# A change to a kernel

A Trainium2 kernel in raw Bass. Each change is traced through the code before it is run; then its result is given, and at the end why.

## The inputs

From the reference program:

~~~python
kernel_name = 'mk_adaln_attn_ffn_d1_seqx_r8_b8c92d'
~~~

The reference program's inputs, by name, type and shape:

~~~text
x: float32 [128, 32, 512]
cond_128: float32 [128, 128]
fside_S_0: float32 [32]
L0_cond_W0: float32 [128, 128]
L0_cond_b0: float32 [128]
L0_cond_W1: float32 [128, 128]
L0_cond_b1: float32 [128]
L0_cond_W2: float32 [128, 8]
L0_cond_b2: float32 [8]
L0_cond_weight: float32 [8, 32, 32, 1]
L0_cond_bias_k: float32 [8, 32]
L0_attn_in_proj_w: float32 [10304, 512]
L0_attn_conv_weight: float32 [6144, 4]
L0_attn_conv_bias: float32 [6144]
L0_attn_dt_bias: float32 [64]
L0_attn_A_log: float32 [64]
L0_attn_D: float32 [64]
L0_attn_norm_weight: float32 [4096]
L0_attn_out_proj_w: float32 [512, 4096]
L0_cond2_weight: float32 [32, 8, 9]
L0_cond2_c_weight: float32 [32, 128]
L0_ffn_qweight: int32 [8, 512, 16]
L0_ffn_lut4: float32 [512, 16]
L0_ffn_lut8: float32 [512, 256]
L0_ffn_bias: float32 [512]
~~~

## The kernel

This version passes the check below. Parts that the changes do not touch are left out, as marked.

~~~python
from contextlib import ExitStack
import concourse.bass as bass
from concourse import mybir
F32 = mybir.dt.float32
# ... lines 5 to 10 stand in the diff
ds = bass.ds
P = 128
NB, L, DM = 128, 32, 512
TOK = NB * L
BLK = 512
NBLK = TOK // BLK
TT = BLK // P
BT = P // L
KC = DM // P
H, HP, NS, G = 64, 64, 128, 8
INNER = H * HP
GN = G * NS
CONV = INNER + 2 * GN
HG = H // G
GI = INNER // G
CT = GI // P
# ... lines 27 to 30 left out
OT = DM // P
NIT = G * NBLK
# ... lines 33 to 45 left out
NCV = 2 + CT
NPJ_ALL = NCV + CT
NWC = NCV + CT + KC
SEGB = TT * HG * L // 512
NSTAGE = 4
# ... lines 51 to 55 left out
RAW_AT = TOP - 4 * (TOK + 2 * TT * DM)
WT_BYTES = 4 * NPJ_ALL * 2 * DM
HT_BYTES = 4 * 2 * KC * BLK
W4_AT = 0
X2P_AT = W4_AT + 4 * OT * DM
X2_AT = X2P_AT + 4 * (BLK // L) * MW
CTX_AT = X2_AT + 4 * TT * DM
# ... lines 63 to 66 left out
class Places:
    def __init__(self, nc, at, end):
        self.nc, self.at, self.end = nc, at, end
    def take(self, name, shape, dt=F32):
        self.at = (self.at + 31) // 32 * 32
        t = self.nc.alloc_sbuf_tensor_at(name, shape, dt, offset=self.at)
# ... lines 73 to 88 left out
def weight_rows(a, n, g):
    if n >= NPJ_ALL:
        return a["L0_attn_out_proj_w"].rearrange("(m r) i -> r m i", r=R)[n - NPJ_ALL, :, ds(g * GI, GI)]
    first = ([2 * INNER + g * NS, 2 * INNER + GN + g * NS] + [INNER + g * GI + c * P for c in range(CT)]
             + [g * GI + c * P for c in range(CT)])
    return a["L0_attn_in_proj_w"][ds(first[n], P), :]
def mix_part(nc, a, sh, ctx):
    def sem(name):
        return ctx.enter_context(nc.semaphore(name))
# ... lines 98 to 122 left out
    bits = Places(nc, sh.wot_at, sh.wnext_at).take("bits", [P, 8, OT, DM], U8)
    w4 = Places(nc, sh.wnext_at, sh.wnext_at + 4 * OT * DM).take("w4", [P, OT, DM])
    ht = [Places(nc, sh.gy_at, sh.gy_at + HT_BYTES).take("ht_out", [P, 2, KC, BLK], F32R), sh.ht]
    over_segr = Places(nc, sh.segr_at, sh.segr_at + 4 * 2 * TT * HG * L)
    leaf = [over_segr.take(f"leaf4_{n}", [P, DM]) for n in range(3)]
    sp_e = over_segr.take("sp_e", [P, 2 * TT * H])
    raw = [nc.alloc_sbuf_tensor_at(f"raw{n}", [P, DM], F32, offset=TOP + 4 * DM * (2 * n + 1)) for n in range(NPJ_ALL)]
    turned = Places(nc, sh.wnext_at + 8 * DM, sh.wnext_at + 16 * DM).take("turned", [P, 2, L // 2, L])
# ... lines 131 to 133 left out
    wdt_t = over_dtx.take("wdt_t", [P, 2, KC, H], F32R)
# ... lines 135 to 140 left out
    wdt = Places(nc, sh.segr_at + 12 * DM, sh.segr_at + 16 * DM).take("wdt", [H, DM])
    aggb_row = Places(nc, sh.acc_at, sh.acc_at + 16 * BLK).take("aggb_row", [2, 4 * BLK], F32R)
    p_mlp, p_wdt = sh.bank[4:6]
    p_h = sh.bank[2:4] + sh.bank[0:2]
    p_agg = sh.bank[0:2]
    p_dt = sh.bank[6:8]
# ... lines 147 to 185 left out
    sh.s_mixed = s_lo
    sh.s_turned = s_wps
    def block_at(place):
        return (place + 1) % NBLK
    def raw_chunk(n):
        if n < NPJ_ALL:
            return raw[n][:, :]
        return sh.stage[n - NPJ_ALL][:, :]
# ... lines 194 to 213 left out
    def sync_part(sp):
# ... lines 215 to 221 left out
        def load_x(j, u):
            sp.dma_start(xb[u][:, :, :], x_blk[ds(j, 1)].rearrange("o p t d -> p (o t) d")).then_inc(s_x[u], 16)
        for n in range(5):
            sp.dma_start(raw_chunk(n), weight_rows(a, n, 0)).then_inc(s_rawin[n], 16)
        for u in range(2):
            sp.sem_inc(s_hst[u], 16)
        load_x(block_at(0), 0)
        for n in (5, 6):
            sp.dma_start(raw_chunk(n), weight_rows(a, n, 0)).then_inc(s_rawin[n], 16)
        load_x(block_at(1), 1)
        for n in (7, 8, 9):
            sp.dma_start(raw_chunk(n), weight_rows(a, n, 0)).then_inc(s_rawin[n], 16)
# ... lines 234 to 244 left out
        for n in range(NPJ_ALL, NWC):
            sp.dma_start(raw_chunk(n), weight_rows(a, n, 0)).then_inc(s_rawin[n], 16)
        for j in range(NBLK):
            u = j % 2
            if j < NBLK - 2:
                sp.wait_ge(s_hp, KC * (j + 1))
# ... lines 251 to 258 left out
            sp.wait_ge(s_lo, KC * (j + 1) + KC)
# ... lines 260 to 265 left out
    def gpsimd_part(pool):
        pool.memset(sh.ident[:, :], 0.0).then_inc(s_const, 1)
# ... lines 268 to 297 left out
    def tensor_part(pe):
        def turn(n):
# ... lines 300 to 315 left out
        pe.transpose(p_mlp[:, NB:NB + L], cw[:, :], sh.ident[0:L, 0:L]).then_inc(s_pe, 1)
# ... lines 317 to 332 left out
        pe.transpose(p_agg[0][0:NEXP, 0:NB], att[:, :], sh.ident[:, :]).then_inc(s_pe, 1)
# ... lines 334 to 345 left out
        def bias_row(j, k, last=False):
            if not last:
                pe.wait_ge(s_lo, KC * j + k + 1)
# ... lines 349 to 358 left out
        def dt_block(j):
            u = j % 2
            pe.wait_ge(s_lo, KC * (j + 1) + KC)
# ... lines 362 to 446 left out
    def scalar_part(act):
# ... lines 448 to 454 left out
        def weight_high(n):
            act.wait_ge(s_wps, n + 1)
            dst, src = high_of(n)
            act.activation(dst, src, ACT.Copy).then_inc(s_whi, 1)
# ... lines 459 to 478 left out
        act.activation(sh.mask_gtr[:, :], sh.mask_gt[:, :], ACT.Copy).then_inc(s_neg, 1)
# ... lines 480 to 496 left out
        def high(j, k):
            if k == 0:
                act.wait_ge(s_hst[j % 2], 16 * (j // 2) + 16)
            act.wait_ge(s_hp, KC * j + k + 1)
            act.activation(ht[j % 2][:, 0, k, :], p_h[k][:, :], ACT.Copy).then_inc(s_hi, 1)
        def low_plane(b):
            act.activation(sh.low_bits[:, b, :, :].rearrange("p t (w k s) -> p t w k s", s=8, k=4), by_position(bits[:, b, :, :]),
                           ACT.Copy).then_inc(s_plane, 1)
        for jj in range(NBLK // 2):
# ... lines 506 to 519 left out
            else:
                act.wait_ge(s_pe, 9)
                act.activation(wdt_t[:, 0, :, :].rearrange("p k h -> p (k h)"), p_wdt[:, 0:KC * H], ACT.Copy).then_inc(s_act, 1)
# ... lines 523 to 542 left out
            if jj == 2:
                act.wait_ge(s_bits, 4)
                act.activation(sh.hi[:, :, :].rearrange("p t (w k s) -> p t w k s", s=8, k=4), by_position(bits[:, 4, :, :]),
                               ACT.Copy).then_inc(s_plane, 1)
# ... lines 547 to 560 left out
    def vector_part(dve):
# ... lines 562 to 585 left out
        dve.sem_inc(s_lo, KC)
# ... lines 587 to 603 left out
        dve.tensor_tensor(aggb[:, 1, :], p_mlp[:, 208:208 + L], aggb[:, 0, :].bitcast(F32), ALU.subtract).then_inc(s_dve, 1)
        dve.wait_ge(s_side, 16)
        dve.tensor_tensor(ctxb[:, :], p_h[0][:, 0:L], side[:, :], ALU.add).then_inc(s_dve, 1)
        def weight_low(n):
            dve.wait_ge(s_whi, n + 1)
            (dst, ready), (hi, src) = low_of(n), high_of(n)
            dve.tensor_tensor(dst, src, hi.bitcast(F32), ALU.subtract).then_inc(ready, 16)
# ... lines 611 to 613 left out
        for u in range(2):
            ins = dve.transpose(turned[:, u, :, :].rearrange("p o t -> p (o t)"), p_agg[u][:, :])
# ... lines 616 to 631 left out
        def low_part(j, k):
            dve.wait_ge(s_hi, KC * j + k + 1)
            dve.tensor_tensor(ht[j % 2][:, 1, k, :], p_h[k][:, :], ht[j % 2][:, 0, k, :].bitcast(F32), ALU.subtract).then_inc(s_lo, 1)
        for k in range(KC):
            low_part(0, k)
        dve.wait_ge(s_act, 4)
        dve.tensor_tensor(wdt_t[:, 1, :, :].rearrange("p k h -> p (k h)"), p_wdt[:, 0:KC * H],
                          wdt_t[:, 0, :, :].rearrange("p k h -> p (k h)").bitcast(F32), ALU.subtract).then_inc(s_dve, 1)
# ... lines 640 to 657 left out
        def decode(jj):
# ... lines 659 to 668 left out
            def next_low(n):
                place = 2 * KC + 6 * jj + n
                low_part(place // KC, place % KC)
                if place in (3 * KC + 2, 5 * KC + 2, 7 * KC + 3):
                    softplus(place // KC // 2 - 1)
# ... lines 674 to 684 left out
            next_low(0)
            join(1, la, lb, 2)
            pair(3, ld)
            next_low(1)
# ... lines 689 to 691 left out
            next_low(2)
# ... lines 693 to 695 left out
            elif jj == OT - 1:
                next_low(3)
            pair(6, lc, 9)
            join(1, lb, ld, 8)
            if jj < OT - 1:
                next_low(3)
            pair(7, ld, 11)
            next_low(4)
            if jj == OT - 1:
                next_low(5)
# ... lines 706 to 710 left out
            if jj < OT - 1:
                next_low(5)
# ... lines 713 to 725 left out
def attend_part(nc, a, sh, ctx):
    def sem(name):
        return ctx.enter_context(nc.semaphore(name))
    place = Places(nc, next_place(nc), RAW_AT)
    sb = place.take
    sh.stage_at = place.at
    stage = [sb(f"stage{n}", [P, DM]) for n in range(NSTAGE)]
    wt, ht, acc = sh.wt, sh.ht, sh.acc
    sh.wot_at = place.at
    wot = sb("wot", [P, 2, CT, DM], F32R)
    sh.wnext_at = place.at
    wnext = sb("wnext", [P, 2, 2, DM], F32R)
    cvw = sb("cvw", [P, NCV, TAPS])
    cvb = sb("cvb", [P, NCV])
# ... lines 740 to 742 left out
    adt = sb("adt", [P, TT, HG])
    adts = sb("adts", [P, 2, TT * HG], F32R)
    rv = sb("rv", [P, TT])
    r = sb("r", [P, TT])
    here = sb("here", [P, DM], U8)
    warm = sb("warm", [P, 1])
    ssum = sb("ssum", [P, TT])
    gy_at = sh.gy_at = place.skip_to_line_of(sh.wot_at)
    gy = sb("gy", [P, CT, 2, BLK], F32R)
    sh.segr_at = place.skip_to_line_of(sh.mask_gtr_at)
    segr = sb("segr", [P, 2, TT * HG, L], F32R)
    decay = y[:, CT // 2:, :].rearrange("p c n -> p (c n)").rearrange("p (t h l) -> p t h l", t=TT, h=HG)
    sh.cbm_at = place.at
    sb("qw_room", [P, TT, P])
# ... lines 757 to 771 stand in the diff
    s_wt = [sem(f"s2_wt{n}") for n in range(NCV + CT)]
    s_wot = sem("s2_wot")
    sh.s_wt, sh.s_wot = s_wt, s_wot
# ... lines 775 to 777 left out
    s_accin = sem("s2_accin")
    s_xin = [sem(f"s2_xin{t}") for t in range(TT)]
    s_accst = sh.s_accst
# ... lines 781 to 787 left out
    s_segr = sem("s2_segr")
# ... lines 789 to 795 left out
    s_step = sem("s2_dt_spread")
    s_stepped = sem("s2_decay_times_dt")
# ... lines 798 to 800 left out
    s_u = sem("s2_u")
    s_uhi = sem("s2_uhi")
# ... lines 803 to 814 left out
    NPJ = NCV + CT
    cw = a["L0_attn_conv_weight"]
    cb = a["L0_attn_conv_bias"].rearrange("(c o) -> c o", o=1)
    d_v = a["L0_attn_D"].rearrange("(g c u) -> u g c", g=G, u=2)
    nw_v = a["L0_attn_norm_weight"].rearrange("(g c p) -> g p c", g=G, p=P)
    def load_conv_params(g, queue):
        for lo, n, c0 in ((0, 1, INNER + g * NS), (1, 1, INNER + GN + g * NS), (2, CT, g * GI)):
            queue.dma_start(cvw[:, lo:lo + n, :], cw[ds(c0, n * P), :].rearrange("(c p) k -> p c k", p=P)).then_inc(s_cvp, 16)
            queue.dma_start(cvb[:, lo:lo + n], cb[ds(c0, n * P), :].rearrange("(c p) o -> p (c o)", p=P)).then_inc(s_cvp, 16)
    def first_params(sp):
        sp.sem_inc(s_accst, 16)
        sp.sem_inc(s_ht, 16)
        load_conv_params(0, sp)
        load_d_norm(0, sp)
    sh.first_params = first_params
    def load_d_norm(g, queue):
        for u in range(2):
            queue.dma_start(dsk[u * HP:(u + 1) * HP, :], d_v[u, ds(g, 1), :].to_broadcast([HP, CT])).then_inc(s_dnp, 16)
        queue.dma_start(nw[:, :], nw_v[ds(g, 1)].rearrange("o p c -> p (o c)")).then_inc(s_dnp, 16)
    def sync_part(sp):
# ... lines 835 to 863 stand in the diff
            if over:
                sp.wait_ge(s_proj, NPJ * it + 7)
                sp.dma_start(sh.w4_nat[:, :, :].rearrange("p t i -> p (t i)"), sh.w4_d).then_inc(sh.s_w, 16)
# ... lines 867 to 869 left out
                    for s in range(R):
                        sp.dma_start(sh.x2p0[s * L:(s + 1) * L, bs, 1:1 + P], x2p_v[0, s, :, bs, :]).then_inc(sh.s_x2p[0][h], 16)
                sp.dma_start(sh.x2_0[:, :, :, :].rearrange("p t r m -> p t (r m)"), acc_v[0]).then_inc(sh.s_x2[0], 16)
# ... lines 873 to 883 stand in the diff
                    sp.dma_start(z[:, t, :], x_v[j, :, t, :]).then_inc(s_xin[t], 16)
            if over:
                sp.dma_start(sh.ctx_all[:, :], sh.ctxb_d.rearrange("b o -> (b o)").partition_broadcast(P)).then_inc(sh.s_par, 16)
# ... lines 887 to 893 stand in the diff
                load_d_norm(nxt, sp)
                sp.wait_ge(s_out, TT * (it + 1))
                for k in range(KC):
                    sp.dma_start(wot[:, :, :, k * P:(k + 1) * P].rearrange("p a c n -> p (a c) n").bitcast(F32),
                                 sh.wt_d[ds(g, 1), NPJ + k].rearrange("o p (a n) -> p (o a) n", n=P)).then_inc(s_wot, 16)
            sp.wait_ge(s_acc, TT * it + 2 * TT)
            sp.dma_start(acc_v[j], acc[:, :, :]).then_inc(s_accst, 16)
        sp.sem_inc(s_nst, 32)
        sp.wait_ge(sh.s_turned, NWC)
        for j in range(NBLK):
            step(0, j, False, first=True)
        with sp.Fori(1, G - 1) as g:
            for j in range(NBLK):
                step(g, j, False)
        for j in range(NBLK):
# ... lines 909 to 914 stand in the diff
                pool.wait_ge(s_adt, 4 * it + 3 + half)
                pool.wait_ge(s_seg, SEGB * it + SEGB)
                pool.tensor_tensor(segr[:, half, :, :], adts[:, half, :].bitcast(F32).unsqueeze(2).to_broadcast([P, TT * HG, L]),
                                   sh.mask_le[:, :].unsqueeze(1).to_broadcast([P, TT * HG, L]), ALU.mult).then_inc(s_segr, 1)
            pool.wait_ge(s_m, SEGB * it + SEGB)
            pool.sem_inc(s_stepgo, 1)
            pool.tensor_tensor(step_of[:, :, :, :], sh.dt[:, ds(TT * j, TT), ds(HG * g, HG)].unsqueeze(3).to_broadcast([P, TT, HG, L]),
                               sh.mask_le[:, :].unsqueeze(1).unsqueeze(1).to_broadcast([P, TT, HG, L]), ALU.mult).then_inc(s_step, 1)
        def decay_products(g, j):
            it = NBLK * g + j
            pool.wait_ge(s_step, it + 1)
            for q in range(SEGB):
                tiles = slice(q * TT // SEGB, (q + 1) * TT // SEGB)
                pool.wait_ge(s_exp, SEGB * it + q + 1)
                pool.tensor_tensor(decay[:, tiles, :, :], decay[:, tiles, :, :], step_of[:, tiles, :, :], ALU.mult).then_inc(s_stepped, 1)
# ... lines 930 to 933 left out
        pool.wait_ge(s_segr, 4)
# ... lines 935 to 937 left out
        for n, (base, step, cm) in enumerate(((0, -CG, 1), (CG - 1, CG, -1))):
# ... lines 939 to 941 left out
        pool.wait_ge(sh.s_cbn, 16 * R * (L // CG))
        pool.wait_ge(sh.s_mask, 4)
        decay_products(0, 0)
# ... lines 945 to 953 stand in the diff
                for r_out in range(R):
                    k = R * q + s - r_out
                    if 0 <= k < KW:
                        pool.tensor_tensor(sh.cbq[rows, q, r_out, :].rearrange("p (g o) -> p g o", o=CG),
                                           sh.cbn[rows, :, k].unsqueeze(1).to_broadcast([L, L // CG, CG]), same,
# ... lines 959 to 977 stand in the diff
        pool.memset(sh.x2p0[:, :, 0:1], 0.0).then_inc(sh.s_halo, 1)
# ... lines 979 to 985 stand in the diff
                pb = bank[PROJ_BANK[n]]
                for q, (l, rr) in enumerate(PASSES):
                    for k in range(KC):
                        ins = pe.matmul(pb[:, :], wt[:, n, l, k, :], ht[:, rr, k, :],
                                        start=(q == 0 and k == 0), stop=(q == 2 and k == KC - 1))
                ins.then_inc(s_proj, 1)
            def turn_x(t):
                for c in range(CT):
                    ins = pe.transpose(bank[XT[t]][:, c * P:(c + 1) * P], xc[:, 2 + c, t * P:(t + 1) * P], sh.ident[:, :])
# ... lines 995 to 1004 left out
            def sum_segments():
                pe.wait_ge(s_segr, 2 * it + 4)
                pe.wait_ge(s_acc, TT * it + TT)
                for q in range(SEGB):
                    for half in range(2):
                        ins = pe.matmul(bank[SEG[q]][:, :], sh.mask_gtr[:, :],
                                        segr[:, half, q * 2 * HG:(q + 1) * 2 * HG, :].rearrange("p h l -> p (h l)"),
# ... lines 1012 to 1014 left out
            for n in range(NCV):
                if n == 0:
                    pe.wait_ge(s_y, CT * it + CT)
                elif n >= 3:
                    pe.wait_ge(s_conv, NCV * it + n - 2)
                project(n)
                if n == NCV - 3:
                    sum_segments()
            for c in range(CT - 2):
                pe.wait_ge(s_conv, NCV * it + 4 + c)
                project(NCV + c)
            pe.wait_ge(s_wot, 16 * KC * g + 16 * KC)
            pe.wait_ge(s_silu, NCV * it + 2)
            pe.wait_ge(s_rv, it + 1)
            for t in range(TT):
                for b in range(BT):
                    cols = slice(t * P + b * L, t * P + (b + 1) * L)
                    ins = pe.matmul(bank[CB][b * L:(b + 1) * L, t * L:(t + 1) * L], xc[:, 0, cols], xc[:, 1, cols],
                                    start=True, stop=True)
            ins.then_inc(s_cb, 1)
            pe.wait_ge(s_silu, NCV * it + NCV)
            pe.wait_ge(s_exp, SEGB * it + SEGB)
# ... lines 1037 to 1039 left out
            project(NCV + CT - 2)
            pe.wait_ge(s_m, SEGB * it + 2 * SEGB)
            pe.wait_ge(s_dtx, TT * it + TT)
            pe.wait_ge(s_z, CT * it + CT + 2)
            pe.wait_ge(s_conv, NCV * it + NCV)
# ... lines 1045 to 1055 stand in the diff
                    pe.wait_ge(s_y, CT * it + 2 * CT)
                    pe.wait_ge(s_sqsum, (CT - 1) * (it + 1))
                    for t in range(TT):
                        ins = pe.transpose(bank[SSQ][:, t * P:(t + 1) * P], y[:, 0, t * P:(t + 1) * P], sh.ident[:, :])
                    ins.then_inc(s_sqturn, 1)
                pe.wait_ge(s_ulo, CT * it + c + 1)
# ... lines 1062 to 1079 stand in the diff
        pe.wait_ge(sh.s_x2p[0][0], 16 * R)
# ... lines 1081 to 1087 stand in the diff
                act.activation(xc[:, n, :], xc[:, n, :], ACT.Silu).then_inc(s_silu, 1)
            def gate(c):
                act.wait_ge(s_proj, NPJ * it + NCV + c + 1)
                act.activation(z[:, c, :], bank[PROJ_BANK[NCV + c]][:, :], ACT.Silu).then_inc(s_z, 1)
            def skip(c):
                act.activation(xc[:, 2 + c, :], xc[:, 2 + c, :], ACT.Copy, scale=dsk[:, c:c + 1]).then_inc(s_skip, 1)
            def high(c):
                act.wait_ge(s_u, CT * it + c + 1)
                act.activation(gy[:, c, 0, :], z[:, c, :], ACT.Copy).then_inc(s_uhi, 1)
            def square(c):
                act.activation(y[:, c, :], y[:, c, :], ACT.Square).then_inc(s_sq, 1)
            def tap(n):
                act.wait_ge(s_proj, NPJ * it + n + 1)
                if n == 0:
                    act.wait_ge(s_cvp, 16 * NCP * g + 16 * NCP)
# ... lines 1103 to 1114 stand in the diff
            for q in range(SEGB):
                act.wait_ge(s_seg, SEGB * it + SEGB + q + 1)
                act.activation(decay[:, 2 * q:2 * q + 2, :, :].rearrange("p t h l -> p (t h l)"),
                               bank[SEG[q]][:, :], ACT.Exp).then_inc(s_exp, 1)
# ... lines 1119 to 1124 stand in the diff
            gate(1)
            for t in range(TT):
                act.wait_ge(s_xt, TT * it + t + 1)
                act.activation(dtx[:, t, :], bank[XT[t]][:, :], ACT.Copy).then_inc(s_dtx, 1)
            act.wait_ge(s_dnp, 16 * NDP * g + 16 * NDP)
            skip(0)
            skip(1)
# ... lines 1132 to 1144 stand in the diff
            square(3)
            act.wait_ge(s_sqturn, it + 1)
            act.wait_ge(s_rv, it + 1)
# ... lines 1148 to 1154 stand in the diff
            attend(G - 1, j, False)
    def vector_part(dve):
        lut8 = sh.lut8[:, :, :].rearrange("p t c -> p (t c)").bitcast(I32)
        la, lb, lc, ld = (x[:, :] for x in leaf)
        def attend(wt_tile, gl, j, prepare, first=False):
            g = G // OT * wt_tile + gl
# ... lines 1161 to 1163 left out
            def pair(n, dst, done):
                w8_step(done)
                dve.tensor_scalar(dst.bitcast(I32), sh.mask0[:, wt_tile, :], lut8[:, ds(NLOW * it + 2 * n + 1, 1)],
                                  lut8[:, ds(NLOW * it + 2 * n, 1)], ALU.bitwise_and, ALU.bitwise_xor).then_inc(s_w8, 1)
            def join(b, dst, src, done=None):
                if done is not None:
                    w8_step(done)
                    dve.sem_inc(s_w8go, 1)
                dve.copy_predicated(dst, sh.low_bits[:, b, wt_tile, :], src).then_inc(s_w8, 1)
            def find_here(done):
                w8_step(done)
                dve.tensor_scalar(here[:, :], sh.hi[:, wt_tile, :], sh.code_no[:, ds(NBLK * gl + j, 1)], None,
                                  ALU.is_equal).then_inc(s_w8, 1)
            dve.wait_ge(s_segr, 2 * it + 2)
            dve.tensor_tensor(adt[:, :, :], sh.dt[:, ds(TT * j, TT), ds(HG * g, HG)],
                              sh.neg_a[:, ds(HG * g, HG)].unsqueeze(1).to_broadcast([P, TT, HG]), ALU.mult).then_inc(s_adt, 1)
# ... lines 1180 to 1185 left out
            dve.tensor_tensor(adts[:, 1, :], adt_v, adts[:, 0, :].bitcast(F32), ALU.subtract).then_inc(s_adt, 1)
            for n in range(NCV):
                dve.wait_ge(s_tap, NCV * it + n + 1)
                for k in range(1, TAPS):
                    src = bank[PROJ_BANK[n]][:, :].rearrange("p (b l) -> p b l", l=L)[:, :, 0:L - k]
                    dst = xc[:, n, :].rearrange("p (b l) -> p b l", l=L)[:, :, k:L]
                    ins = dve.scalar_tensor_tensor(dst, src, cvw[:, n, TAPS - 1 - k:TAPS - k], dst, ALU.mult, ALU.add)
                    if k < TAPS - 1:
                        ins.then_inc(s_cvstep, 1)
                        dve.wait_ge(s_cvstep, (TAPS - 2) * (NCV * it + n) + k)
# ... lines 1196 to 1201 left out
            def scan_matrix(q):
                tiles = slice(q * TT // SEGB, (q + 1) * TT // SEGB)
                if q == 0:
                    dve.wait_ge(s_cb, it + 1)
                dve.wait_ge(s_stepped, SEGB * it + q + 1)
                products = bank[CB][:, 0:TT * L].rearrange("p (t l) -> p t l", t=TT)
                dve.tensor_tensor(m[:, tiles, :, :], products[:, tiles, :].unsqueeze(2).to_broadcast([P, TT // SEGB, HG, L]),
                                  decay[:, tiles, :, :], ALU.mult).then_inc(s_m, 1)
            for q in range(SEGB):
# ... lines 1211 to 1213 left out
            pair(4, lb, 6)
            pair(5, ld, 7)
            join(2, la, lc)
# ... lines 1217 to 1227 stand in the diff
            def by_residue(plane):
                return plane.rearrange("p (t b l) -> p b t l", t=TT, l=L)
            def add_skip(c):
# ... lines 1231 to 1243 left out
                dve.tensor_tensor(y[:, 0, :], y[:, 0, :], y[:, c, :], ALU.add).then_inc(s_sqsum, 1)
            dve.wait_ge(s_dnp, 16 * NDP * g + 16 * NDP)
            add_skip(0)
# ... lines 1247 to 1255 stand in the diff
            add_squares(1)
            add_skip(3)
            low(2)
# ... lines 1259 to 1268 left out
            dve.sem_inc(s_w8go, 1)
            dve.copy_predicated(sh.w8[:, wt_tile, :], here[:, :], la).then_inc(s_w8, 1)
            dve.wait_ge(s_r, it + 1)
            if first:
                dve.wait_ge(s_accst, 16 * it + 16)
            else:
                dve.wait_ge(s_accin, 16 * (it - NBLK) + 16)
            for t in range(TT):
                dve.wait_ge(s_out, TT * it + t + 1)
                if first:
# ... lines 1279 to 1281 left out
                before = z[:, t, :].rearrange("p (m r) -> p r m", r=R) if first else by_remainder(acc[:, t, :])
                dve.scalar_tensor_tensor(by_remainder(acc[:, t, :]), by_remainder(bank[OUT[t]][:, :]), r[:, t:t + 1], before,
                                         ALU.mult, ALU.add).then_inc(s_acc, 1)
        with dve.Fori(0, NBLK) as j:
            attend(0, 0, j, True, first=True)
        with dve.Fori(0, NBLK) as j:
            attend(0, 1, j, True)
        for wt_tile in range(1, OT):
            with dve.Fori(0, G // OT - (wt_tile == OT - 1)) as gl:
                with dve.Fori(0, NBLK) as j:
                    attend(wt_tile, gl, j, True)
        with dve.Fori(0, NBLK) as j:
# ... lines 1294 to 1303 stand in the diff
        dve.sem_inc(s_rv, 1)
        dve.sem_inc(s_m, SEGB)
        dve.sem_inc(s_w8, 1)
    return ((open_gpsimd, open_tensor, open_scalar, open_vector),
            (sync_part, gpsimd_part, tensor_part, scalar_part, vector_part))
def mix_and_attend(nc, a, sh):
    with ExitStack() as ctx:
        sh.bank = [sh.low_banks[:, n, :] for n in range(BT)] + [ctx.enter_context(nc.psum_tensor(f"bank{n}", [P, 512], F32)) for n in range(BT, 8)]
# ... lines 1312 to 1346 left out
def stage3(nc, a, sh, out):
    with ExitStack() as ctx:
        def sb(name, shape, dt=F32):
            return ctx.enter_context(nc.sbuf_tensor(name, shape, dt))
        def sem(name):
            return ctx.enter_context(nc.semaphore(name))
        w4, ctxb, bias, cbq = sh.w4_nat, sh.ctx_all, sh.bias, sh.cbq
        wq_at = next_place(nc)
        wq = sb("wq", [P, 2, 2, R, DM], F32R)
        x2 = [sh.x2_0, sb("x2_1", [P, TT, R, P])]
        x2p = [sh.x2p0, sb("x2p1", [P, BLK // L, MW])]
        xb = sb("x2b", [P, TT, DM])
# ... lines 1359 to 1365 left out
        res = [sb(f"res{u}", [P, TT, DM]) for u in range(2)]
# ... lines 1367 to 1396 left out
        with nc.Block() as block:
# ... lines 1398 to 1401 left out
            def _(sp):
                def load_rows(jj, u):
                    sp.dma_start(x2[u][:, :, :, :].rearrange("p t r m -> p t (r m)"),
                                 x2_v[ds(2 * jj + u, 1)].rearrange("o p t d -> p (o t) d")).then_inc(s_x2[u], 16)
                def load_phases(jj, u, halves=(0, 1)):
                    for h in halves:
                        bs = slice(h * BLK // L // 2, (h + 1) * BLK // L // 2)
                        for s in range(R):
                            sp.dma_start(x2p[u][s * L:(s + 1) * L, bs, 1:1 + P],
                                         x2p_v[ds(2 * jj + u, 1), s, :, bs, :].rearrange("o i b m -> i (o b) m")).then_inc(s_x2p[u][h], 16)
                def store(jj, u, t):
                    sp.wait_ge(s_fin, no(jj, u, t) + 1 + TT)
                    sp.dma_start(out_v[ds(2 * jj + u, 1), t].rearrange("o p d -> p (o d)"), res[u][:, t, :]).then_inc(s_out[u], 16)
                for u in range(2):
                    sp.sem_inc(s_out[u], 16 * TT)
                load_phases(0, 1)
                load_rows(0, 1)
                sp.wait_ge(sh.s_accst, 16 * NIT + 16)
                with sp.Fori(0, NJJ - 1) as jj:
# ... lines 1421 to 1434 left out
            def _(pool):
                pool.memset(x2p[1][:, :, 0:1], 0.0).then_inc(s_halo, 1)
                pool.memset(x2p[1][:, :, 1 + P:], 0.0).then_inc(s_halo, 1)
                def low(jj, u, t):
                    pool.wait_ge(s_x3hi, no(jj, u, t) + 1)
                    pool.tensor_tensor(x3t[:, 1, t, :, :].rearrange("p r n -> p (r n)"), x3[t % 2][:, :, :].rearrange("p r n -> p (r n)"),
                                       x3t[:, 0, t, :, :].rearrange("p r n -> p (r n)").bitcast(F32), ALU.subtract).then_inc(s_x3lo, 1)
# ... lines 1442 to 1450 left out
                with pool.Fori(0, NJJ - 1) as jj:
# ... lines 1452 to 1459 left out
            def _(pe):
                pe.sem_inc(s_y, TT)
                n = 0
                pe.wait_ge(s_w, 16)
                for w in (w4, sh.w8):
                    for r in range(R):
                        if READ_OUT[n]:
                            pe.wait_ge(s_wlo, READ_OUT[n])
                        for t in range(OT):
                            ins = pe.transpose(p_tr[n][:, t * P:(t + 1) * P], w[:, t, :].rearrange("p (m r) -> p r m", r=R)[:, r, :],
                                               sh.ident[:, :])
# ... lines 1471 to 1503 left out
            def _(act):
                def weights_high(q):
                    for r in range(R):
                        act.wait_ge(s_wps, R * q + r + 1)
                        act.activation(wq[:, q, 0, r, :], p_tr[R * q + r][:, :], ACT.Copy).then_inc(s_whi, 1)
                def tile(j, t):
                    act.wait_ge(s_x3, TT * j + t + 3)
                    act.wait_ge(s_y, TT * j + t + 1)
                    act.activation(x3t[:, 0, t, :, :], x3[t % 2][:, :, :], ACT.Copy).then_inc(s_x3hi, 1)
# ... lines 1513 to 1524 left out
            def _(dve):
                dve.sem_inc(s_x3, 2)
                dve.sem_inc(s_x3lo, 2)
                dve.sem_inc(s_sqs, 2)
                dve.sem_inc(s_hot, 4)
                dve.sem_inc(s_fin, TT)
                def weights_low(q):
                    for r in range(R):
                        dve.wait_ge(s_whi, R * q + r + 1)
                        dve.tensor_tensor(wq[:, q, 1, r, :], p_tr[R * q + r][:, :], wq[:, q, 0, r, :].bitcast(F32), ALU.subtract).then_inc(s_wlo, 1)
# ... lines 1535 to 1581 left out
def build(nc, a, out):
    sh = Shared()
    with ExitStack() as ctx:
        def sb(name, shape, dt=F32):
            return ctx.enter_context(nc.sbuf_tensor(name, shape, dt))
        ctx.enter_context(nc.allow_non_contiguous_dma(reason="parameters laid out by channel, a few KB"))
        sh.ident = sb("ident", [P, P])
        sh.ones = sb("ones", [P, P])
        sh.w8 = sb("w8", [P, OT, DM])
        sh.cbn = sb("cbn", [P, CG, KW])
        sh.cbq = sb("cbq", [P, NQ, R, L])
        sh.gmask = sb("gmask", [P, P])
        def sem(name):
            return ctx.enter_context(nc.semaphore(name))
        sh.s_accst = sem("residual_stored")
        sh.s_cbn = sem("conv2_weights_loaded")
        sh.s_mask = sem("conv2_mask")
        sh.s_cbq = sem("conv2_weights_spread")
        sh.s_halo = sem("halo_zeroed")
        sh.s_w = sem("w4_loaded")
        sh.s_par = sem("ctx_bias_loaded")
        sh.s_x2 = [sem(f"rows_loaded{u}") for u in range(2)]
        sh.s_x2p = [[sem(f"phases_loaded{u}{h}") for h in range(2)] for u in range(2)]
        sh.s_cv = sem("conv2_done")
        sh.low_banks = ctx.enter_context(nc.psum_tensor("low_banks", [P, BT, 512], F32))
        sh.p_cv = [sh.low_banks[:, u, :] for u in range(2)]
        def at_top(name, shape, offset, dt=F32):
            return nc.alloc_sbuf_tensor_at(name, shape, dt, offset=TOP + offset)
        sh.mix = nc.alloc_sbuf_tensor_at("mix", [P, NBLK * TT, P], F32, offset=RAW_AT)
        sh.xb = [nc.alloc_sbuf_tensor_at(f"xb{u}", [P, TT, DM], F32, offset=RAW_AT + 4 * TOK + 4 * TT * DM * u) for u in range(2)]
        sh.xc = nc.alloc_sbuf_tensor_at("xc", [P, NCV, BLK], F32, offset=RAW_AT)
        sh.z = nc.alloc_sbuf_tensor_at("z", [P, CT, BLK], F32, offset=RAW_AT + 4 * NCV * BLK)
        sh.y = nc.alloc_sbuf_tensor_at("y", [P, CT, BLK], F32, offset=RAW_AT + 4 * (NCV + CT) * BLK)
        sh.leaf8 = [nc.alloc_sbuf_tensor_at(f"leaf8_{n}", [P, DM], F32, offset=RAW_AT + 4 * (NCV + 2 * CT) * BLK + 4 * DM * n) for n in range(2)]
        sh.wt = at_top("wt", [P, NCV + CT, 2, KC, P], 0, F32R)
        sh.ht = at_top("ht", [P, 2, KC, BLK], WT_BYTES, F32R)
        sh.acc = at_top("acc", [P, TT, DM], WT_BYTES + HT_BYTES)
        sh.w4_nat = at_top("w4_nat", [P, OT, DM], W4_AT)
        sh.x2p0 = at_top("x2p0", [P, BLK // L, MW], X2P_AT)
        sh.x2_0 = at_top("x2_0", [P, TT, R, P], X2_AT)
        sh.ctx_all = at_top("ctx_all", [P, TOK], CTX_AT)
        sh.bias = at_top("bias", [P, DM], BIAS_AT)
        attn = ctx.enter_context(ExitStack())
        def sb2(name, shape, dt=F32):
            return attn.enter_context(nc.sbuf_tensor(name, shape, dt))
        sh.mask_cb = sb2("mask_cb", [P, P])
        sh.mask_gt = sb2("mask_gt", [P, P])
        sh.mask_gtr_at = next_place(nc)
        sh.mask_gtr = sb2("mask_gtr", [P, P], F32R)
        sh.mask_le = sb2("mask_le", [P, L])
        sh.neg_half = sb2("neg_half", [P, TT])
        sh.code_no = sb2("code_no", [P, NLOW])
        sh.dt = sb2("dt_all", [P, TOK // P, H])
        sh.neg_a = sb2("neg_a", [P, H])
        sh.mask0 = sb2("mask0", [P, OT, DM], I32)
        sh.low_bits = sb2("low_bits", [P, 4, OT, DM], U8)
        sh.hi = sb2("hi_code", [P, OT, DM], U8)
        sh.lut8 = sb2("lut8", [P, OT, NCODE])
        sh.h_d = nc.dram_tensor("h_d", (NBLK, P, 2 * KC * BLK), F32).ap()
        sh.acc_d = nc.dram_tensor("acc_d", (TOK, DM), F32).ap()
        sh.aggb_d = nc.dram_tensor("aggb_d", (2, NB, L), F32).ap()
        sh.ctxb_d = nc.dram_tensor("ctxb_d", (NB, L), F32).ap()
        sh.wt_d = nc.dram_tensor("wt_d", (G, NWC, P, 2 * KC * P), F32).ap()
        sh.w4_d = nc.dram_tensor("w4_d", (P, OT * DM), F32).ap()
# ... lines 1646 to 1666 left out
~~~

## The check

Each version is built for the chip and then run in the instruction-level simulator with its race detector on. The run must end, and the outputs must be finite and agree with the reference within bounds. A version can fail by a data race, a semaphore race, a deadlock, NaN or inf, wrong values, a read of memory that it has not written, or a refusal by the build. The simulator fills memory that was never written with NaN and refuses most reads of bytes that still belong to an earlier tile. The race detector takes semaphore waits and drains, with what follows from them, as order. Queue order serves between TensorE's matmuls and transposes, except in the row-tile case below; on another engine it does not order a compute instruction's write after an earlier compute instruction's read, whatever the distance. It also counts as data races, when nothing orders them, two engines on one PSUM bank and 32-partition quadrant, reads included; two matmuls from different row tiles of one tiling mode into one bank and quadrant; and two Pool instructions in which different Q7 cores both read or both write the same 16 partitions, the cores being counted from each operand's start partition. A wait on an engine's compute instruction covers its earlier compute instructions. Most reads of SBUF or PSUM bytes last written under another tensor's name are refused, padding included.

## Change 1, to the kernel above

~~~diff
--- before.py
+++ after.py
@@ -5,6 +5,7 @@
 F32R = mybir.dt.float32r
 I32 = mybir.dt.int32
 U8 = mybir.dt.uint8
+U16 = mybir.dt.uint16
 ALU = mybir.AluOpType
 ACT = mybir.ActivationFunctionType
 AX = mybir.AxisListType
@@ -757,15 +758,21 @@
     sh.dtx_at = place.at
     dtx = sb("dtx", [P, TT, GI])
     m = nc.alloc_sbuf_tensor_at("m", [P, TT, HG, L], F32, offset=gy_at)
+    halves = [nc.alloc_sbuf_tensor_at(f"halves{u}", [P, 2, DM], U16, offset=gy_at + 8 * TT * HG * L + 4 * DM * u) for u in range(2)]
+    turned = [nc.alloc_sbuf_tensor_at(f"turned_halves{u}", [P, 2 * KC, P], U16, offset=sh.wnext_at + 8 * DM * u + 4 * DM) for u in range(2)]
     step_of = nc.alloc_sbuf_tensor_at("step_of", [P, TT, HG, L], F32, offset=gy_at + 4 * TT * HG * L)
     leaf = stage[2:] + sh.leaf8
     sh.stage, sh.wot = stage, wot
     sh.acc_at = TOP + WT_BYTES + HT_BYTES
     bank = sh.bank
-    XT, SEG, CB, OUT, SSQ, NEXT = (4, 5, 6, 7), (4, 5), 3, (4, 5, 6, 7), 3, (5, 6)
+    XT, SEG, CB, OUT, SSQ = (4, 5, 6, 7), (4, 5), 3, (4, 5, 6, 7), 3
     scanned = sh.low_banks
     s_raw = [sem(f"s2_raw{u}") for u in range(2)]
-    s_nps = sem("s2_nps")
+    s_nsplit = sem("s2_next_split")
+    s_nturn = [sem(f"s2_next_turned{u}") for u in range(2)]
+    s_ngo = sem("s2_next_turn_may_start")
+    s_nready = sem("s2_next_halves_there")
+    s_njoin = sem("s2_next_joined")
     s_nhi = sem("s2_nhi")
     s_nlo = sem("s2_nlo")
     s_nst = sem("s2_nst")
@@ -835,29 +842,58 @@
         acc_v = sh.acc_d.rearrange("(j t p) d -> j p t d", t=TT, p=P)
         def load_h(j):
             sp.dma_start(ht[:, :, :, :].rearrange("p a k n -> p (a k n)").bitcast(F32), sh.h_d[j]).then_inc(s_ht, 16)
-        def next_chunks(j):
-            return 2 + j, (j % 2 if j < NBLK - KC else NPJ + j - (NBLK - KC))
         def load_raw(g, j):
-            for u, n in enumerate(next_chunks(j)):
-                sp.dma_start(stage[u][:, :], weight_rows(a, n, g)).then_inc(s_raw[u], 16)
+            for u in range(2):
+                if j < NBLK - 1:
+                    sp.dma_start(stage[u][:, :], weight_rows(a, 2 * j + u, g)).then_inc(s_raw[u], 16)
+                else:
+                    sp.sem_inc(s_raw[u], 16)
+        def store_next(g, j):
+            for u in range(2):
+                if j > 0:
+                    sp.dma_start(sh.wt_d[ds(g, 1), 2 * (j - 1) + u].rearrange("o p n -> p (o n)"),
+                                 wnext[:, u, :, :].rearrange("p a n -> p (a n)").bitcast(F32)).then_inc(s_nst, 16)
+                else:
+                    sp.sem_inc(s_nst, 16)
+        def turn_next(it):
+            sp.wait_ge(s_nst, 32 * it + 64)
+            sp.sem_inc(s_ngo, 1)
+            for u in range(2):
+                sp.wait_ge(s_nsplit, 2 * it + u + 1)
+                sp.sem_inc(s_ngo, 1)
+                sp.dma_start_transpose(turned[u][:, :, :], halves[u][:, :, :].rearrange("p a n -> p (a n)")).then_inc(s_nturn[u], 16)
         x_v = a["x"].rearrange("b i d -> (b i) d").rearrange("(j t p) d -> j p t d", t=TT, p=P)
         def step(g, j, last, first=False):
             it = NBLK * g + j
             over = last and j == NBLK - 1
             nxt = g + 1
             turn = j == NBLK - 1 and not last
-            sp.wait_ge(s_accst, 16 * it + 16)
-            if not last:
-                load_raw(nxt, j)
+            def exchange():
+                if not last:
+                    sp.wait_ge(s_nlo, 2 * it + 2)
+                    sp.sem_inc(s_ngo, 1)
+                    load_raw(nxt, j)
+                    store_next(g, j)
+                sp.wait_ge(s_accst, 16 * it + 16)
+                if not first:
+                    sp.dma_start(acc[:, :, :], acc_v[j]).then_inc(s_accin, 16)
+                else:
+                    sp.sem_inc(s_ngo, 1)
+            if not turn:
+                exchange()
+                if not last:
+                    turn_next(it)
             if turn:
                 sp.wait_ge(s_nst, 32 * it + 32)
-            if not first:
-                sp.dma_start(acc[:, :, :], acc_v[j]).then_inc(s_accin, 16)
-            if turn:
+                sp.sem_inc(s_ngo, 1)
                 for n in range(NPJ - 1):
                     sp.wait_ge(s_proj, NPJ * it + n + 1)
                     sp.dma_start(wt[:, n, :, :, :].rearrange("p a k n -> p (a k n)").bitcast(F32),
                                  sh.wt_d[ds(g, 1), n].rearrange("o p n -> p (o n)")).then_inc(s_wt[n], 16)
+                    if n == NCV - 3:
+                        exchange()
+                    elif n == NCV - 1:
+                        turn_next(it)
                     if n == NCV:
                         sp.wait_ge(s_conv, NCV * (it + 1))
                         load_conv_params(nxt, sp)
@@ -873,11 +909,6 @@
             sp.wait_ge(s_proj, NPJ * (it + 1))
             if not over:
                 load_h((j + 1) % NBLK)
-            if not last:
-                sp.wait_ge(s_nlo, 2 * it + 2)
-                for u, n in enumerate(next_chunks(j)):
-                    sp.dma_start(sh.wt_d[ds(g, 1), n].rearrange("o p n -> p (o n)"),
-                                 wnext[:, u, :, :].rearrange("p a n -> p (a n)").bitcast(F32)).then_inc(s_nst, 16)
             if first:
                 for t in range(TT):
                     sp.wait_ge(s_ulo, CT * it + t + 1)
@@ -887,7 +918,6 @@
                 sp.dma_start(sh.bias[:, :], a["L0_ffn_bias"].partition_broadcast(P)).then_inc(sh.s_par, 16)
             if turn:
                 n = NPJ - 1
-                sp.wait_ge(s_nst, 32 * it + 64)
                 sp.dma_start(wt[:, n, :, :, :].rearrange("p a k n -> p (a k n)").bitcast(F32),
                              sh.wt_d[ds(g, 1), n].rearrange("o p n -> p (o n)")).then_inc(s_wt[n], 16)
                 sp.wait_ge(s_u, CT * (it + 1))
@@ -909,6 +939,17 @@
             step(G - 1, j, True)
         sp.wait_ge(s_nst, 32 * NBLK * (G - 1) + 32)
     def gpsimd_part(pool):
+        def join_next(it):
+            for u in range(2):
+                pool.wait_ge(s_nturn[u], 16 * it)
+                pool.sem_inc(s_nready, 1)
+                pool.tensor_copy(stage[u][:, :].bitcast(U16).rearrange("p (n a) -> p a n", a=2),
+                                 turned[u][:, :, :].rearrange("p (a k) c -> p a (k c)", a=2)).then_inc(s_njoin, 1)
+        def low_next(it):
+            for u in range(2):
+                pool.wait_ge(s_nhi, 2 * it + u + 1)
+                pool.tensor_tensor(wnext[:, u, 1, :], stage[u][:, :], wnext[:, u, 0, :].bitcast(F32),
+                                   ALU.subtract).then_inc(s_nlo, 1)
         def scan_products(g, j):
             it = NBLK * g + j
             for half in range(2):
@@ -945,9 +986,12 @@
         root(0)
         spread = 0
         for s in range(R):
+            join_next(1 + s)
             scan_products(0, 1 + s)
-            pool.wait_ge(s_segr, 2 * s + 6)
-            pool.wait_ge(s_step, s + 2)
+            low_next(1 + s)
+            decay_products(0, 1 + s)
+            pool.wait_ge(s_nlo, 2 * s + 4)
+            pool.wait_ge(s_stepped, SEGB * s + 2 * SEGB)
             rows = slice(s * L, (s + 1) * L)
             same = sh.gmask[rows, rows].rearrange("p (g o) -> p g o", o=CG)
             for q in range(NQ):
@@ -959,19 +1003,22 @@
                                            ALU.mult).then_inc(sh.s_cbq, 1)
                         spread += 1
             pool.wait_ge(sh.s_cbq, spread)
-            decay_products(0, 1 + s)
             root(1 + s)
-        def scan_pass(g, j):
+        def scan_pass(g, j, prepare):
+            if prepare:
+                join_next(NBLK * g + j)
             scan_products(g, j)
+            if prepare:
+                low_next(NBLK * g + j)
             decay_products(g, j)
             root(NBLK * g + j)
         with pool.Fori(1 + R, NBLK) as j:
-            scan_pass(0, j)
+            scan_pass(0, j, True)
         with pool.Fori(1, G - 1) as g:
             with pool.Fori(0, NBLK) as j:
-                scan_pass(g, j)
+                scan_pass(g, j, True)
         with pool.Fori(0, NBLK - 1) as j:
-            scan_pass(G - 1, j)
+            scan_pass(G - 1, j, False)
         scan_products(G - 1, NBLK - 1)
         decay_products(G - 1, NBLK - 1)
         pool.wait_ge(s_proj, NPJ * (NIT - 1) + 7)
@@ -979,7 +1026,7 @@
         pool.memset(sh.x2p0[:, :, 1 + P:], 0.0).then_inc(sh.s_halo, 1)
         root(NIT - 1)
     def tensor_part(pe):
-        def attend(g, j, prepare):
+        def attend(g, j):
             it = NBLK * g + j
             def project(n):
                 pe.wait_ge(s_wt[n], 16 * g + 16)
@@ -1045,11 +1092,6 @@
             for c in range(CT):
                 ins = scan(c)
             ins.then_inc(s_yp, 1)
-            for u in range(2 if prepare else 0):
-                pe.wait_ge(s_raw[u], 16 * it + 16)
-                for k in range(KC):
-                    ins = pe.transpose(bank[NEXT[u]][:, k * P:(k + 1) * P], stage[u][:, k * P:(k + 1) * P], sh.ident[:, :])
-                ins.then_inc(s_nps, 1)
             project(NCV + CT - 1)
             for c in range(CT):
                 if c == CT - 1:
@@ -1062,18 +1104,14 @@
                 for t in range(TT):
                     if c == 0 and OUT[t] in PROJ_BANK[NCV + CT - 2:]:
                         pe.wait_ge(s_z, CT * it + CT + 3 + PROJ_BANK[NCV + CT - 2:].index(OUT[t]))
-                    elif c == 0 and prepare and OUT[t] in NEXT:
-                        pe.wait_ge(s_nlo, 2 * it + NEXT.index(OUT[t]) + 1)
                     for q, (l, rr) in enumerate(PASSES):
                         ins = pe.matmul(bank[OUT[t]][:, :], gy[:, c, l, t * P:(t + 1) * P], wot[:, rr, c, :],
                                         start=(c == 0 and q == 0), stop=(c == CT - 1 and q == 2))
                     if c == CT - 1:
                         ins.then_inc(s_out, 1)
-        with pe.Fori(0, G - 1) as g:
+        with pe.Fori(0, G) as g:
             with pe.Fori(0, NBLK) as j:
-                attend(g, j, True)
-        with pe.Fori(0, NBLK) as j:
-            attend(G - 1, j, False)
+                attend(g, j)
         pe.wait_ge(s_y, CT * NIT + CT)
         pe.wait_ge(sh.s_cbq, NCBQ)
         pe.wait_ge(sh.s_halo, 2)
@@ -1081,7 +1119,7 @@
         for t in range(2):
             conv2(pe, bank[t], sh.x2p0, sh.cbq, t).then_inc(sh.s_cv, 1)
     def scalar_part(act):
-        def attend(g, j, prepare):
+        def attend(g, j, prepare, opening=False):
             it = NBLK * g + j
             def silu(n):
                 act.wait_ge(s_conv, NCV * it + n + 1)
@@ -1103,12 +1141,18 @@
                 act.activation(xc[:, n, :], bank[PROJ_BANK[n]][:, :], ACT.Identity, bias=cvb[:, n:n + 1],
                                scale=cvw[:, n, TAPS - 1:TAPS]).then_inc(s_tap, 1)
             def next_high(u):
-                if prepare:
-                    act.wait_ge(s_nps, 2 * it + u + 1)
-                    act.wait_ge(s_nst, 32 * it + 32)
-                    act.activation(wnext[:, u, 0, :], bank[NEXT[u]][:, :], ACT.Copy).then_inc(s_nhi, 1)
+                act.wait_ge(s_njoin, 2 * it + u + 1)
+                act.wait_ge(s_nst, 32 * it + 32)
+                act.activation(wnext[:, u, 0, :], stage[u][:, :], ACT.Copy).then_inc(s_nhi, 1)
+            def next_split(u):
+                act.wait_ge(s_raw[u], 16 * it + 16)
+                act.activation(halves[u][:, :, :], stage[u][:, :].bitcast(U16).rearrange("p (n a) -> p a n", a=2),
+                               ACT.Copy).then_inc(s_nsplit, 1)
             act.activation(warm[:, :], sh.ones[:, 0:1], ACT.Silu)
             tap(0)
+            if prepare and not opening:
+                next_high(0)
+                next_high(1)
             for n in range(1, NCV - 2):
                 tap(n)
                 silu(n - 1)
@@ -1119,6 +1163,9 @@
             tap(NCV - 2)
             silu(NCV - 3)
             tap(NCV - 1)
+            if prepare:
+                next_split(0)
+                next_split(1)
             silu(NCV - 2)
             silu(NCV - 1)
             gate(0)
@@ -1132,13 +1179,13 @@
             gate(2)
             skip(2)
             skip(3)
-            next_high(0)
             high(0)
-            next_high(1)
             square(0)
             gate(3)
             high(1)
             square(1)
+            for u in range(2 if prepare else 0):
+                act.wait_ge(s_nturn[u], 16 * it + 16)
             high(2)
             square(2)
             high(3)
@@ -1148,7 +1195,10 @@
             for t in range(TT):
                 ins = act.activation(bank[SSQ][:, t * P:(t + 1) * P], bank[SSQ][:, t * P:(t + 1) * P], ACT.Copy, accum_out=ssum[:, t:t + 1])
             ins.then_inc(s_ssq, 1)
-        with act.Fori(0, G - 1) as g:
+        attend(0, 0, True, opening=True)
+        with act.Fori(1, NBLK) as j:
+            attend(0, j, True)
+        with act.Fori(1, G - 1) as g:
             with act.Fori(0, NBLK) as j:
                 attend(g, j, True)
         with act.Fori(0, NBLK) as j:
@@ -1217,11 +1267,6 @@
             join(1, lb, ld, 9)
             pair(6, lc, 10)
             pair(7, ld, 11)
-            def next_low(u):
-                if prepare:
-                    dve.wait_ge(s_nhi, 2 * it + u + 1)
-                    dve.tensor_tensor(wnext[:, u, 1, :], bank[NEXT[u]][:, :], wnext[:, u, 0, :].bitcast(F32),
-                                      ALU.subtract).then_inc(s_nlo, 1)
             def low(c):
                 dve.wait_ge(s_uhi, CT * it + c + 1)
                 dve.tensor_tensor(gy[:, c, 1, :], z[:, c, :], gy[:, c, 0, :].bitcast(F32), ALU.subtract).then_inc(s_ulo, 1)
@@ -1247,9 +1292,7 @@
             gated(0)
             add_skip(1)
             low(0)
-            next_low(0)
             gated(1)
-            next_low(1)
             add_skip(2)
             low(1)
             gated(2)
@@ -1294,10 +1337,13 @@
             attend(OT - 1, G // OT - 1, j, False)
     def open_gpsimd(pool):
         pool.sem_inc(s_segr, 2)
+        pool.sem_inc(s_njoin, 2)
+        pool.sem_inc(s_nlo, 2)
     def open_tensor(pe):
         pe.sem_inc(s_seg, SEGB)
     def open_scalar(act):
         act.sem_inc(s_z, CT)
+        act.sem_inc(s_nhi, 2)
     def open_vector(dve):
         dve.sem_inc(s_y, CT)
         dve.sem_inc(s_acc, TT)
~~~

### Trace

1. The hunks in order.
 - Hunk 1: adds `U16`.
 - Hunk 2: `halves[u]` in the `gy` bytes, `turned[u]` in the `wnext` bytes; drops `NEXT` and `s_nps`; adds `s_nsplit`, `s_nturn`, `s_ngo`, `s_nready`, `s_njoin`.
 - Hunk 3 (SP): new `load_raw`, `store_next`, `turn_next`, `exchange`; new chunk numbering.
 - Hunks 4 and 5: the old store and one `s_nst` wait go.
 - Hunks 6 to 8 (Pool): `join_next`, `low_next`; `decay_products` moves ahead of the `cbq` spread.
 - Hunks 9 to 12 (PE): transposes into banks 5 and 6 go, with the `s_raw` and `s_nlo` waits.
 - Hunks 13 to 17 (ACT): `next_split`, a moved `next_high`, a wait on `s_nturn`, a peeled first trip.
 - Hunks 18 and 19 (DVE): `next_low` goes.
 - Hunk 20: opening increments of 2 on `s_njoin`, `s_nlo`, `s_nhi`.

2. Bytes. TT=4, HG=8, L=32, DM=512, CT=4, NBLK=8. `gy` is 4·2·512·4 = 16384 bytes, 4096 per c. `m` is 0..4096, `step_of` 4096..8192, `halves0` 8192..10240, `halves1` 10240..12288, so both halves are exactly `gy[:, 2]`. `turned[u]` is 8·128·2 = 2048 bytes at 4096u+2048, exactly `wnext[:, u, 1, :]`. No space is added.

3. Is the data movement right? `next_split` gives halves[p,a,n] = 16-bit half a of W[p,n]. The transpose of [128,1024] in blocks of 128 columns gives turned[c, 4a+k, p] = half a of W[p,128k+c]. `join_next` reads `"p (a k) c -> p a (k c)"` and writes `"p (n a) -> p a n"`, so stage[c,128k+p] = W[p,128k+c], the layout that the removed PE transposes produced. A 16-bit integer through ScalarE's FP32 path or Pool's copy is below 2^24, so it is exact.

4. Is the transpose legal? The Trainium skill's DMA page requires HWDGE issue, an SBUF destination, a 2-byte dtype, partitions in multiples of 16 and 32-byte alignment. SP issues it, with 128 partitions, and the offsets are multiples of 2048 from the recorded bases. `wnext_at` is read as `place.at` before `take` rounds up to 32, but `wot` before it is 16384 bytes from a rounded start; if `take` leaves `at` at the tile's end, as its name implies, the base is aligned. Both transposes leave on one SP stream, so the two-stream corruption does not arise. The builder's treatment of the 3-D destination and the size-changing `bitcast(U16)` is not printed, so a small doubt remains.

5. Chunk numbers. NCV=6, NPJ=10, NWC=14. `load_raw` at j=0..6 loads 2j and 2j+1, so 0..13. `store_next` at j=1..7 stores 2(j-1)+u, so 0..13. At j=7 the old stage data is split and turned again; at the next j=0 it is joined but `store_next` only increments. Every chunk is stored once.

6. Are reads of `wt_d` at the turn after the stores? At it=7 `sp.wait_ge(s_nst, 32 * it + 32)` covers the stores of j=1..6, chunks 0..11. `wt` needs 0..9. `wot` needs 10..13; chunks 12 and 13 are stored in `exchange()` at n=3, and `turn_next` at n=5 waits 32·it+64 before the `wot` loads. The removed wait is therefore replaced.

7. Counts. `s_njoin` opens at 2; `join_next(1)` brings 3 and 4, and `next_high` at it=1 waits 2·1+u+1 = 3, 4. `s_nhi` opens at 2 likewise and `low_next(1)` waits 3, 4. `s_nlo` opens at 2; SP at it=0 waits 2, at it=1 waits 4. `s_nst` opens at 32; after it=0 it is 64, which `turn_next(0)` wants. A middle trip, it=20: njoin 41 and 42, nlo 42, nst 704 after the store. The last, it=55: `join_next(55)` wants nturn 880, from transposes 0..54; the final SP wait is 32·56+32 = 1824, met exactly. All close.

8. The `stage` chain: the load lands, `s_raw`, split, `s_nsplit`, transpose, `s_nturn`, Pool overwrites `stage`, `s_njoin`, `next_high` reads, `s_nhi`, `low_next` reads, `s_nlo`, SP reloads. Each hand-over has its wait. The first load at it=0 follows `sp.wait_ge(sh.s_turned, NWC)`.

9. The `turned`/`wnext` alias: may `low_next` overwrite `turned` while Pool's own copy still reads it? Pool order would not serve, but `pool.wait_ge(s_nhi, ...)` follows `next_high`, which waited on `s_njoin` from that copy. May the next transpose overwrite `wnext[:, u, 1]` while the store reads it? `sp.wait_ge(s_nst, 32 * it + 64)` stands before it. `next_high` waits 32·it+32 before rewriting plane 0. The store reads bytes written as `wnext` by ACT and Pool.

10. The `halves`/`gy[:, 2]` alias. The split at it follows tap 5, whose `s_proj` wait covers PE's OUT matmuls of it-1. `high(2)` writes `gy[:, 2, 0]`, but only after `act.wait_ge(s_nturn[u], 16 * it + 16)` for both u. `low(2)` on DVE writes the bytes of `halves1`, after `s_uhi` from `high(2)`. PE reads them after both. Closed.

11. First trip against the mixing stage: `ht_out`, `w4` and mix's `turned` lie under these bytes, and the waits for their stores are in lines left out. Transposes come from SP after its mix stream; the split waits on `s_raw` from that same SP stream. DVE's mix work precedes the convolutions that tap 5 depends on through PE. The printed lines show no new gap, though the store waits themselves are unseen.

12. Is there a cycle? ACT at it waits early for `join_next(it)`, which wants only the transposes of it-1. `low_next(it)` follows `scan_products(it)`, whose waits are DVE's `s_adt` of it and results of it-1. SP then loads; ACT splits after tap 5; SP turns; ACT reaches `high(2)`. PE's projections up to 5 wait for nothing SP issues in this step. At the turn `exchange` waits projection 3 and `turn_next` follows projection 5, both reached without it. `decay_products` needs `s_exp`, which ACT issues before the split, and Pool has by then issued `low_next`. No cycle.

13. Pool cores around the `cbq` spread: the earlier full-width instructions need to be finished. `s_nlo` 2s+4 equals the count after `low_next(1+s)`, and `s_stepped` SEGB·s+2·SEGB that after `decay_products(0, 1+s)`; waiting on these covers earlier Pool work, including `segr` and `step_of`. `sh.s_cbq` closes the other side.

14. PE banks 5 and 6 without `NEXT`: beside OUT, their other users are XT (`s_dtx` waited) and SEG (`s_exp` waited); the `s_z` test is kept. The old last group already ran with `prepare` false and exactly these waits, since both dropped conditions contained `prepare`.

15. Semaphore races: `s_raw` and `s_nst` mix `sem_inc` with DMA increments, all issued by SP, which before the next ones has waited on `s_nsplit` (raised after ACT's wait on `s_raw`) and on `s_nst` at 32·it+64. The next `s_nturn` increment needs `s_nsplit(it)`, which follows `s_raw(it)`, `s_nlo(it)` and so Pool's wait on the previous value. `s_ngo` and `s_nready` are never waited on.

16. Weighing: no fault was found. The riskiest new access is ACT and DVE writing `gy[:, 2]` over `halves` while the transposes read, closed by `act.wait_ge(s_nturn[u], 16 * it + 16)` before `high(2)`. What remains is builder acceptance of the transpose form and the unseen mix waits. The forecast is a pass.

Verdict before the run: it passes the check (chance of passing: 80 in 100).

### Result

The version passed the check. It also gave the right result on a Trainium2 chip.

## Why change 1 passed

A near version failed with a data race:

~~~text
RaceCondition: Single-core race (core 0)
WRITE(gy_82) without proper synchronization with prior op READ(halves0_87) that updates s2_next_turned0 to 16, but this WRITE only waited on s2_next_turned0 >= 0. The prior op is SDMA packets on HWDGE queue of SP (qSPDynamicHW) engines 0,1,2,3,4,5,6,7,8,9,10,11,12,13,14,15 (#67 on engine 0).
Prior Instruction I-252 :  SP DmaTransposeAnt out=[dt.uint16@turned_halves0_89_set:[[1024, 128], [128, 8], [1, 128]]] in=[dt.uint16@halves0_87_set:[[1024, 128], [1, 1024]]] tile_src_rows=16 tile_src_cols=128  update:S[s2_next_turned0]+=16
[cut]
~~~

From that version to this one:

~~~diff
--- before.py
+++ after.py
@@ -1185,4 +1185,6 @@
             high(1)
             square(1)
+            for u in range(2 if prepare else 0):
+                act.wait_ge(s_nturn[u], 16 * it + 16)
             high(2)
             square(2)
~~~

The easiest place to break is the reuse of `gy`. `halves[u]` is placed at `gy_at + 8 * TT * HG * L + 4 * DM * u`, so `halves0` occupies bytes 8192 to 10240, exactly `gy[:, 2, 0, :]`, and `halves1` occupies 10240 to 12288, exactly `gy[:, 2, 1, :]`. SP's `dma_start_transpose` reads them asynchronously. In the same step ACT's `high(2)` writes plane 0 and DVE's `low(2)` writes plane 1.

The line that holds it is `act.wait_ge(s_nturn[u], 16 * it + 16)`, for both u, before `high(2)`. DVE inherits the order through `dve.wait_ge(s_uhi, CT * it + c + 1)`.

The near version lacks only those two lines. Its message names a write of `gy_82` against the read of `halves0_87` by I-252, with `s2_next_turned0` waited only to 0 where 16 was due. The printed part of the message does not name the writing instruction; the bytes of `halves0` are `gy[:, 2, 0, :]`, which in the printed code only `high(2)` writes under the name `gy`, and the count of 16 is that of `it` = 0. `s_nsplit` shows only that the split was written, not that the transpose has read it.

The deciding rule is in the code's addresses and waits, and the DMA skill page agrees that only the full semaphore count shows a DMA finished. The old kernel had no `halves` in `gy`, so no transpose's read needed protecting there.

The trace in hindsight. The forecast was right, and step 10 decided it: it named the shared bytes and the wait that the near version lacks.

Step 1 is false in its numbering. "Hunks 9 to 12 (PE)", "Hunks 13 to 17 (ACT)", "Hunks 18 and 19 (DVE)" and "Hunk 20" do not fit: the diff has 19 hunks, with PE in 9 to 11, ACT's in 12 to 16, DVE's in 17 and 18, and the opening increments in 19. Nothing later depends on it.

The other counts recount correctly, among them 42, 704, 880 and 1824.

Step 4's doubt about the 3-D destination and the `bitcast(U16)` is settled by the pass, as are the mix-stage waits of step 11 for the checker. Both rested on left-out lines or the builder.

To carry over. When a DMA's source is placed in bytes that another tensor uses later in the same step, find what orders each later writer after that DMA's read, such as a wait on its full completion count; a wait on the instruction that filled the source is not enough.
